# A change to a kernel

A Trainium2 kernel in raw Bass. Each change is traced through the code before it is run; then its result is given, and at the end why.

## The inputs

The reference program's inputs, by name, type and shape:

~~~text
L0_attn_hidden_states: float32 [1, 4096, 256]
L0_attn_Wq: float32 [256, 512]
L0_attn_Wk: float32 [256, 512]
L0_attn_Wv: float32 [256, 512]
L0_attn_Wbeta: float32 [256, 64]
L0_attn_Wtg: float32 [256, 64]
L0_attn_mode_logits: float32 [8, 8]
L0_attn_log_decay: float32 [8, 8]
L0_attn_omega_log_scale: float32 [8, 8]
L0_attn_Wg: float32 [256, 512]
L0_attn_Wo: float32 [512, 256]
L0_ffn_Wr: float32 [256, 8]
L0_ffn_br: float32 [8]
L0_ffn_W1: float32 [8, 256, 1024]
L0_ffn_b1: float32 [8, 1024]
L0_ffn_W2: float32 [8, 1024, 256]
L0_ffn_b2: float32 [8, 256]
L0_c: float32 [1, 256]
L0_wmod: float32 [256, 1536]
~~~

## The kernel

This version passes the check below. Parts that the changes do not touch are left out, as marked.

~~~python
from contextlib import ExitStack
import numpy as np
import concourse.bass as bass
from concourse import mybir
F32 = mybir.dt.float32
U32 = mybir.dt.uint32
ALU = mybir.AluOpType
ACT = mybir.ActivationFunctionType
AX = mybir.AxisListType.X
P = 128
T = 4096
D = 256
KC = D // P
H, M, DK = 8, 8, 64
FR = DK // 2
C = 32
NT = T // P
NC = P // C
Q = 16
HQ = Q // 2
HH = H // 2
E, HID, TOPK = 8, 1024, 2
# ... lines 23 to 30 left out
ROUND0 = 1.5 * 2.0 ** 23
# ... lines 32 to 44 left out
    before = (k[:, None] < k[None, :]).astype(f)
# ... lines 46 to 85 left out
    turns = np.array(rows, np.float64).astype(f).reshape(-1)
# ... lines 87 to 93 left out
def build(nc, x_in, Wq, Wk, Wv, Wbeta, Wtg, mode_logits, log_decay, omega_log, Wg, Wo,
# ... lines 95 to 102 left out
    with outer, ctx:
        names = {}
        def sem(name):
            if name not in names:
                names[name] = outer.enter_context(nc.semaphore(name))
            return names[name]
        start = {
            "sync": {},
            "vector": dict.fromkeys(["xn_ready", "xn2_ready", "dve_bank_free0", "dve_bank_free1", "state_ready0", "state_ready1",
                                     "out_taken0", "out_taken1", "dvs_ready0", "dvs_ready1", "rhs_ready0", "rhs_ready1", "outT_ready", "k_rotated",
                                     "combined0", "combined1", "y_free0", "y_free1"], 1),
# ... lines 114 to 121 stand in the diff
            return value + start_of.get(name, 0)
        def raise_starts(eng, engine):
            for name, value in start[engine].items():
                eng.sem_inc(sem(name), value)
        def sbo(name, shape, dt=F32):
            return outer.enter_context(nc.sbuf_tensor(name, shape, dt))
        def sb(name, shape, dt=F32):
            return ctx.enter_context(nc.sbuf_tensor(name, shape, dt))
        banks = [outer.enter_context(nc.psum_tensor(f"bank{i}", [P, 512], F32)) for i in range(6)]
        last_two = outer.enter_context(nc.psum_tensor("last_two", [P, 2, 512], F32))
        banks += [last_two[:, 0], last_two[:, 1]]
        bank_act = banks[0:2]
        bank_dve = banks[2:4]
        bank_mem = banks[4:6]
        bank_upd = banks[6:8]
        cmat = sbo("cmat", [P, const_mat.shape[1]])
        o = 0
        ident = cmat[:, o:o + P]; o += P
# ... lines 140 to 143 left out
        before = cmat[:, o:o + P]; o += P
# ... lines 145 to 148 left out
        ones = sbo("ones", [P, P])
# ... lines 150 to 183 left out
        hT4 = sb("hT4", [P, KC, NC, 4, C])
        select = sb("select", [P, HQ, P])
# ... lines 186 to 191 stand in the diff
        w_col = sb("w_col", [P, 1])
        sg = sb("sg", [P, P])
# ... lines 194 to 200 stand in the diff
        outT = sb("outT", [P, H // 2, P])
        v_sb = sb("v_sb", [P, NC, HH * DK])
        unit = sb("unit", [P, HH, P])
# ... lines 204 to 208 left out
        tt = sb("tt", [P, NC, HQ, C])
# ... lines 210 to 212 left out
        tmp = sb("tmp", [P, 4, HQ * P])
        cos_t = sb("cos_t", [P, HQ, P])
        sin_t = sb("sin_t", [P, HQ, P])
# ... lines 216 to 222 stand in the diff
        gc_end = sb("gc_end", [P, 2, HQ, NC])
        pw = sb("pw", [P, NC, HQ, C])
        prod = sb("prod", [P, HH * P])
# ... lines 226 to 233 stand in the diff
        t_prob = t_flat.rearrange("p (i j) -> p i j", i=C)
        t_diagonal = t_flat[:, 0:C * C:C + 1]
        sq = rhs[:].rearrange("p q v -> p (q v)").rearrange("p (h t) -> p h t", h=HH)
# ... lines 237 to 241 left out
        small = tmp[:, 1, 0:40 * Q].rearrange("p (k q) -> p k q", q=Q)
        bcast64 = tmp[:, 2, 0:2 * H * M].rearrange("p (k n) -> p k n", k=2)
        c_col = tmp[:, 3, 0:KC]
# ... lines 245 to 253 stand in the diff
            def __init__(self, name, before_each):
                self.name, (self.before, self.each) = name, before_each
# ... lines 256 to 265 left out
        class Turns:
# ... lines 267 to 269 left out
            def bank(self):
                return self.k % 2
            def uses(self):
                return self.base * self.each + self.k
# ... lines 274 to 285 left out
        def _(sp):
# ... lines 287 to 309 left out
            sp.dma_start(slots_dram[0:E * CAP, :].rearrange("(a p g) d -> p a (g d)", p=P, g=8),
                         zero_row.unsqueeze(1).broadcast_to([P, 8, 2048])).then_inc(sem("slots_cleared"), 16)
            sp.wait_ge(sem("slots_cleared"), 16)
            sp.sem_inc(sem("zero_read"), 1)
# ... lines 314 to 329 left out
        def _(pe):
# ... lines 331 to 343 left out
            mm.then_inc(sem("mod_ready"), 1)
# ... lines 345 to 348 left out
            def to_act(emit):
                b, uses = to_scalar.bank(), to_scalar.uses_of_bank()
                pe.wait_ge(sem(f"act_bank_free{b}"), since(f"act_bank_free{b}", uses))
                emit(bank_act[b]).then_inc(sem("act_bank_full"), 1)
                to_scalar.next()
            def to_dve(emit):
                b, uses = to_vector.bank(), to_vector.uses_of_bank()
                pe.wait_ge(sem(f"dve_bank_free{b}"), since(f"dve_bank_free{b}", uses))
                emit(bank_dve[b]).then_inc(sem("dve_bank_full"), 1)
                to_vector.next()
# ... lines 359 to 370 left out
                def emit(b):
                    for hl in range(HH):
                        for k in range(KC):
                            mm = pe.matmul(b[:, hl * P:hl * P + P],
                                           wqk_sb[:, k, hh * HH + hl].rearrange("p s f -> p (s f)"),
                                           hT[:, k, :], start=(k == 0), stop=(k == KC - 1))
                    return mm
                to_act(emit)
            def sum_squares(u):
                pe.wait_ge(sem("squares_ready"), u + 1)
                to_act(lambda b: pe.matmul(b[:, :], same_norm, sq.rearrange("p h t -> p (h t)"), start=True, stop=True))
            def columns(n):
                pe.wait_ge(sem("spread_ready"), n + 1)
                def emit(b):
                    for c in range(NC):
                        mm = pe.matmul(b[:, c * 2 * Q:(c + 1) * 2 * Q],
                                       xg[:, c].rearrange("p a j -> p (a j)"), of_quad, start=True, stop=True)
                    return mm
                to_dve(emit)
            def rows(group):
                for b4 in range(2):
                    def emit(b):
                        for ql in range(4):
                            mm = pe.matmul(b[:, ql * P:ql * P + P], select[:, b4 * 4 + ql, :], row_group[:, group, :],
                                           start=True, stop=True)
                        return mm
                    to_dve(emit)
            def replicate(u, quarters, to):
                pe.wait_ge(sem("unit_ready"), u + 1)
                for s in quarters:
# ... lines 401 to 406 stand in the diff
                def emit(b):
                    for q in range(HQ):
                        for r in range(2):
                            for s in SIDES:
                                mm = pe.matmul(b[s, q * 2 * C:(q + 1) * 2 * C], ke[:, c, r, q, s],
                                               kq[:, r, q, :, c * C:c * C + C], start=(r == 0), stop=(r == 1))
                    return mm
                to_dve(emit)
            def values(u, hh):
                pe.wait_ge(sem("hT4_ready"), (u - hh) + 2)
                for c2 in range(2):
                    def emit(b):
                        for c in range(2):
                            for k in range(KC):
                                mm = pe.matmul(b[:, c * HH * DK:(c + 1) * HH * DK],
                                               hT4[:, k, 2 * c2 + c].rearrange("p m j -> p (m j)"),
                                               wv_sb[:, k, hh * HH * DK:(hh + 1) * HH * DK],
                                               start=(k == 0), stop=(k == KC - 1))
                        return mm
                    to_act(emit)
            def out_gate(n):
                def emit(b):
                    for hp in range(H // 2):
                        for k in range(KC):
                            mm = pe.matmul(b[:, hp * P:hp * P + P], wg_sb[:, k, hp * P:hp * P + P], hT[:, k, :],
                                           start=(k == 0), stop=(k == KC - 1))
                    return mm
                to_act(emit)
            def memory_read(v, hh, c):
                vc = 4 * v + c
                for g in range(2):
                    pe.wait_ge(sem(f"state_ready{g}"), since(f"state_ready{g}", vc))
                    pe.wait_ge(sem(f"dv_ready{g}"), since(f"dv_ready{g}", vc))
                    pe.wait_ge(sem(f"out_taken{g}"), since(f"out_taken{g}", vc))
                    for q in range(4 * g, 4 * g + 4):
                        for r in range(2):
                            for s in SIDES:
                                mm = pe.matmul(bank_mem[g][s, q % 4 * DK:q % 4 * DK + DK], ke[:, c, r, q, s],
                                               state[:, hh * HQ + q, r, :], start=(r == 0), stop=(r == 1))
                    mm.then_inc(sem(f"ks_full{g}"), 1)
            def out_bank(g, side):
                return bank_mem[g][SIDES[side], 4 * DK:4 * DK + C]
            def corrections(v, hh, c):
# ... lines 450 to 459 stand in the diff
                            for side in range(2):
                                q = 4 * g + 2 * side + j
                                mm = pe.matmul(out_bank(g, side), state[:, hh * HQ + q, r, :], qg[:, r, q, c * C:c * C + C],
                                               start=(j == 0 and r == 0), stop=False)
                    mm.then_inc(sem(f"dv_full{g}"), 1)
            def update_and_outputs(v, c):
                vc = 4 * v + c
                for g in range(2):
                    pe.wait_ge(sem(f"dvs_ready{g}"), since(f"dvs_ready{g}", vc + 1))
                    pe.wait_ge(sem("kte_ready"), vc + 1)
                    for q in range(4 * g, 4 * g + 4):
                        for r in range(2):
                            for s in SIDES:
                                mm = pe.matmul(bank_upd[g][s, (q % 4) * P + r * DK:(q % 4) * P + r * DK + DK],
                                               kte[:, r, q, s], dvs[:, q, :], start=True, stop=True)
                    mm.then_inc(sem(f"upd_full{g}"), 1)
                    pe.wait_ge(sem(f"dv_ready{g}"), since(f"dv_ready{g}", vc + 1))
                    pe.wait_ge(sem("pw_ready"), since("pw_ready", v + 1))
# ... lines 478 to 481 left out
                    mm.then_inc(sem(f"out_full{g}"), 1)
            def project_out(t):
                pe.wait_ge(sem("outT_ready"), since("outT_ready", 8 * t + 8))
                def emit(b):
                    for hp in range(H // 2):
                        mm = pe.matmul(b[:, 0:D], outT[:, hp, :], wo_sb[:, hp, :], start=(hp == 0), stop=(hp == 3))
                    return mm
                to_dve(emit)
            def route(t):
# ... lines 491 to 494 left out
                def logits(b):
                    for k in range(KC):
                        mm = pe.matmul(b[:, 0:E], h2T[:, k, :], wr_sb[:, k, :], start=(k == 0), stop=(k == KC - 1))
                    return mm
                to_dve(logits)
            def rank_choices(t):
                pe.wait_ge(sem("chosen_ready"), t + 1)
                def ranks(b):
# ... lines 503 to 508 stand in the diff
                project(n, hh)
            def half(n, hh, first=False, last=False):
                u = 2 * n + hh
                v = u - 1
                vh = 1 - hh
# ... lines 514 to 544 left out
                    project_out(n - 1)
                values(u, hh)
# ... lines 547 to 560 stand in the diff
                to_scalar.enter_loop(n)
                to_vector.enter_loop(n)
                half(n, 1)
# ... lines 564 to 575 left out
        def _(act):
# ... lines 577 to 579 left out
            act.activation(rho[0:H * M], ld_col[0:H * M], ACT.Sigmoid, scale=-1.0).then_inc(sem("rho_ready"), 1)
# ... lines 581 to 585 left out
            turns = Turns(*ACT_TURNS)
            def take(emit, free=True):
                b, uses = turns.bank(), turns.uses_of_bank()
                act.wait_ge(sem("act_bank_full"), turns.uses() + 1)
                emit(bank_act[b]).then_inc(sem(f"act_bank_free{b}"), 1)
                act.wait_ge(sem(f"act_bank_free{b}"), since(f"act_bank_free{b}", uses + 1))
                turns.next()
            def tile_front(n):
                for k in range(KC):
                    b = turns.bank()
                    act.wait_ge(sem("act_bank_full"), turns.uses() + 1)
                    act.activation(hT[:, k, :], bank_act[b][:, 0:P], ACT.Identity,
                                   scale=mod_col[:, 1, k:k + 1], bias=mod_col[:, 0, k:k + 1]).then_inc(sem("hT_ready"), 1)
                    take(lambda b: act.activation(
                        hT4[:, k], b[:, 0:P].rearrange("p (c j) -> p c j", c=NC).unsqueeze(2).broadcast_to([P, NC, 4, C]),
                        ACT.Identity, scale=mod_col[:, 1, k:k + 1], bias=mod_col[:, 0, k:k + 1]))
# ... lines 602 to 631 stand in the diff
                    act.activation(gb[0:64, :], sg[0:64, :], ACT.Ln).then_inc(sem("g_ready"), 1)
                take(lambda b: act.activation(rn[:].rearrange("p h t -> p (h t)"), b[:, :], ACT.Ln, bias=eps_l2[:]))
                act.activation(rn[:], rn[:], ACT.Exp, scale=-0.5).then_inc(sem("rn_root"), 1)
                if hh == 0:
                    act.wait_ge(sem("g_summed"), n + 1)
                    act.activation(ew[0:64, :], gb[0:64, :], ACT.Exp).then_inc(sem("eg_raw"), 1)
            def expand_ke(v, c):
                for m in range(4):
                    s = slice(32 * m, 32 * m + 32)
                    ins = act.activation(ke[s, c, :, :, 32 * m:32 * m + 32].rearrange("p r q j -> p (r q) j"),
# ... lines 642 to 648 stand in the diff
                if not first:
                    act.wait_ge(sem("state_ready1"), since("state_ready1", 4 * v + 4))
                for b in range(2):
                    act.activation(last_two[:, b], zero[:].broadcast_to([P, 512]), ACT.Copy).then_inc(sem("inverse_cleared"), 1)
# ... lines 653 to 661 stand in the diff
                act.activation(cos_t[:], sin_t[:], ACT.Abs).then_inc(sem("abs_ready"), 1)
                act.wait_ge(sem("abs_ready"), u + 1)
# ... lines 664 to 671 stand in the diff
                    if s == 0 and not first:
# ... lines 673 to 675 left out
                act.sem_inc(sem("replicated"), 1)
                act.wait_ge(sem("dec_arg"), u + 1)
                act.activation(dec[:], dec[:], ACT.Exp).then_inc(sem("dec_ready"), 1)
# ... lines 679 to 686 stand in the diff
                    act.wait_ge(sem("upd_full1"), since("upd_full1", 4 * v + 3))
# ... lines 688 to 694 stand in the diff
                if hh == 0 and not first:
# ... lines 696 to 701 left out
                act.sem_inc(sem("v_ready"), 1)
                if hh == 0:
                    if not first:
# ... lines 705 to 712 stand in the diff
                    roots(*after(n, hh))
                if hh == 0 and not first:
                    gap(n - 1)
                if not first:
# ... lines 717 to 724 stand in the diff
                                                  scale=mod_col[:, 3, k:k + 1], bias=mod_col[:, 2, k:k + 1]))
                act.sem_inc(sem("h2T_ready"), 1)
# ... lines 727 to 733 stand in the diff
                turns.enter_loop(n)
                half(n, 1)
                half(n + 1, 0)
                turns.leave_loop(NT - 1)
# ... lines 738 to 744 stand in the diff
            act.activation(stat2[:, 8:9], stat2[:, 7:8], ACT.Sqrt, bias=eps_ln[:]).then_inc(sem("std2_ready"), 1)
# ... lines 746 to 748 left out
        def _(dve):
            raise_starts(dve, "vector")
            def vec(ins, name, value):
                ins.then_inc(sem(name), 1)
                dve.wait_ge(sem(name), since(name, value))
            pre = [0]
            def lp(ins):
                pre[0] += 1
                vec(ins, "v_setup", pre[0])
# ... lines 758 to 856 left out
            lp(dve.tensor_single_scalar(acc.bitcast(U32), acc.bitcast(U32), 0x7F800000, ALU.bitwise_and))
# ... lines 858 to 863 stand in the diff
            lp(dve.tensor_copy(expert_id[:], cmat[:, o_id:o_id + 2 * E].rearrange("p (a e) -> p a e", a=2)))
            lp(dve.tensor_copy(dropped_at[:], cmat[:, o_id + 2 * E:o_id + 2 * E + 2]))
            lp(dve.memset(ew[:], 0.0))
# ... lines 867 to 869 left out
            turns = Turns(*DVE_TURNS)
            def ln(ins):
                ins.then_inc(sem("v_chain"), 1)
                dve.wait_ge(sem("v_chain"), steps.next())
            def full():
                dve.wait_ge(sem("dve_bank_full"), turns.uses() + 1)
                return bank_dve[turns.bank()]
            def free(ins):
                b, uses = turns.bank(), turns.uses_of_bank()
                ins.then_inc(sem(f"dve_bank_free{b}"), 1)
                dve.wait_ge(sem(f"dve_bank_free{b}"), since(f"dve_bank_free{b}", uses + 1))
                turns.next()
            tm = [tmp[:, i].rearrange("p (q t) -> p q t", q=HQ) for i in range(4)]
            def tile_stats(n):
                dve.wait_ge(sem("x_in"), 16 * n + 16)
                ln(dve.bn_stats(stat[:, 0:6], xt[:]))
                dve.sem_inc(sem("dve_held"), 1)
# ... lines 887 to 892 left out
            def clip_decays(n):
                dve.wait_ge(sem("sg_ready"), n + 1)
                dve.wait_ge(sem("rho_ready"), 1)
                ln(dve.tensor_copy(gb[64:128, :], sg[64:128, :]))
                vec(dve.tensor_scalar(sg[0:64, :], sg[0:64, :], rho[0:64], 1e-6, ALU.mult, ALU.max), "tg_clipped", n + 1)
# ... lines 898 to 904 stand in the diff
                vec(dve.tensor_scalar(ew[0:64, :], ew[0:64, :], w_col[0:64], None, ALU.mult), "eg_ready", n + 1)
            def angle_parts(n, hh, steps_):
                om = omega[:, hh * HQ:hh * HQ + HQ].unsqueeze(2).broadcast_to([P, HQ, P])
                for i in steps_:
                    if i == 0:
                        dve.wait_ge(sem("q_rotated"), since("q_rotated", 2 * n + hh))
# ... lines 911 to 915 left out
                    elif i == 3:
                        ln(dve.tensor_tensor(tm[0], tm[0], tm[1], ALU.subtract))
                    elif i == 4:
# ... lines 919 to 933 stand in the diff
            def take_columns():
                b = full()
                free(dve.tensor_copy(col[:].rearrange("p c a q -> p (c a q)"), b[:, 0:NC * 2 * Q]))
            def decays(u, hh, b4):
                b = full()
                s4 = slice(4 * b4, 4 * b4 + 4)
# ... lines 940 to 952 left out
            def rotate_keys(u, steps_):
                k1, k2 = bank_dve[turns.bank()], bank_dve[1 - turns.bank()]
                for i in steps_:
                    if i == 0:
                        dve.wait_ge(sem("dve_bank_full"), turns.uses() + 2)
# ... lines 958 to 982 left out
            def queries_for_memories(u):
                dve.wait_ge(sem("q_rotated"), since("q_rotated", u + 1))
                for b4 in range(2):
                    b = full()
                    s4 = slice(4 * b4, 4 * b4 + 4)
                    bv = b[:].rearrange("p (q t) -> p q t", q=4)
                    ln(dve.tensor_tensor(qg[:, 0, s4], kq[:, 0, s4, 1, :], bv, ALU.mult))
                    free(dve.tensor_tensor(qg[:, 1, s4], kq[:, 1, s4, 1, :], bv, ALU.mult))
                dve.sem_inc(sem("qg_ready"), 1)
            def chunk_systems(u, c):
                b = full()
# ... lines 994 to 1000 stand in the diff
                for j in range(C - 1):
                    for do in meanwhile.get(j, ()):
                        do()
                    rows, cols = C - 1 - j, j + 1
                    pr = prod[:, 0:rows * cols].rearrange("p (i c) -> p i c", c=cols)
                    below = t_prob[:, j + 1:C, 0:cols]
# ... lines 1007 to 1014 stand in the diff
                if c == 0:
                    dve.wait_ge(sem("eg_col_ready"), v + 1)
                    dve.wait_ge(sem("v_ready"), v + 1)
                    dve.wait_ge(sem("gc_end_ready"), v + 1)
                for g in range(2):
                    dve.wait_ge(sem(f"ks_full{g}"), since(f"ks_full{g}", vc + 1))
# ... lines 1021 to 1026 left out
            def decayed_corrections(v, hh, c):
                vc = 4 * v + c
                for g in range(2):
                    of = slice(4 * g, 4 * g + 4)
                    dve.wait_ge(sem(f"dv_full{g}"), vc + 1)
                    vec(dve.tensor_tensor(dvs[:, of], bank_mem[g][:, 0:4 * DK].rearrange("p (q v) -> p q v", q=4),
                                          dec_end[:, hh, of, c].unsqueeze(2).broadcast_to([P, 4, DK]), ALU.mult), f"dvs_ready{g}", vc + 1)
            def update_memories(v, hh, c):
# ... lines 1035 to 1051 stand in the diff
                dve.wait_ge(sem("xr_in"), 16 * t + 16)
                free(dve.tensor_tensor(xr[:], b[:, 0:D], xr[:], ALU.add))
                dve.sem_inc(sem("x1_ready"), 1)
                ln(dve.bn_stats(stat2[:, 0:6], xr[:]))
                dve.sem_inc(sem("dve_held"), 1)
                vec(dve.bn_aggr(stat2[:, 6:8], stat2[:, 0:6]), "var2_ready", t + 1)
            def second_norm(t):
                dve.wait_ge(sem("std2_ready"), t + 1)
                ln(dve.reciprocal(stat2[:, 9:10], stat2[:, 8:9]))
                dve.wait_ge(sem("rows_sent"), since("rows_sent", t))
                vec(dve.tensor_scalar(xn2[:], xr[:], stat2[:, 6:7], stat2[:, 9:10], ALU.subtract, ALU.mult), "xn2_ready", t + 1)
            def choose(t):
                b = full()
                free(dve.tensor_tensor(lg[:], b[:, 0:E], br_row[:], ALU.add))
                dve.sem_inc(sem("dve_held"), 1)
                ln(dve.max(top[:], lg[:]))
                dve.sem_inc(sem("dve_held"), 1)
# ... lines 1069 to 1097 left out
            def half(n, hh, first=False, last=False):
                u = 2 * n + hh
                v = u - 1
                vh = 1 - hh
                n2, hh2 = after(n, hh)
                def memories(step, c):
# ... lines 1104 to 1118 stand in the diff
                decays(u, hh, 0)
                memories(update_memories, 1)
# ... lines 1121 to 1146 left out
                dve.sem_inc(sem("pw_raw"), 1)
# ... lines 1148 to 1151 left out
                meanwhile = {}
                if hh == 1 and not last:
# ... lines 1154 to 1160 stand in the diff
            tile_norm(0)
            clip_decays(0)
# ... lines 1163 to 1168 stand in the diff
                turns.enter_loop(n)
                half(n, 1)
# ... lines 1171 to 1183 left out
        def _(pool):
            raise_starts(pool, "gpsimd")
            def vec(ins, name, value):
                ins.then_inc(sem(name), 1)
# ... lines 1188 to 1202 stand in the diff
                ins.then_inc(sem("g_chain"), 1)
                pool.wait_ge(sem("g_chain"), steps.next())
            tm = [tmp[:, i].rearrange("p (q t) -> p q t", q=HQ) for i in range(4)]
# ... lines 1206 to 1211 left out
            def scatter(t):
                pool.wait_ge(sem("slots_ready"), t + 1)
                pool.wait_ge(sem("slots_cleared"), 16)
                for k in range(TOPK):
                    pool.sem_inc(sem("pool_held"), 1)
                    pool.indirect_dma_start(out=slots_dram, out_offset=bass.IndirectOffsetOnAxis(ap=scatter_at[:, k:k + 1], axis=0),
# ... lines 1218 to 1237 stand in the diff
                    of = slice(32 * g, 32 * g + 32)
                    pool.sem_inc(sem("pool_held"), 1)
                    ln(pool.tensor_copy(row_group[of, g, :], gb[of, :]))
                pool.wait_ge(sem("eg_ready"), n + 1)
                for g in range(2):
                    of = slice(32 * g, 32 * g + 32)
# ... lines 1244 to 1255 stand in the diff
                ln(pool.tensor_tensor(r3, q2, si, ALU.mult))
                ln(pool.tensor_tensor(kq[:, 0, :, 1, :], tm[2], tm[3], ALU.add))
# ... lines 1258 to 1277 stand in the diff
                half(n, 1)
                half(n + 1, 0)
# ... lines 1280 to 1320 left out
        def _(pool):
            with pool.Fori(0, E // 2) as i:
                for k in range(NBLK):
# ... lines 1324 to 1327 left out
                    pool.sem_inc(sem(f"y_stored{k % 2}"), 1)
        @block2.tensor
        def _(pe):
            pe.wait_ge(sem("b1_in"), 16)
            pe.transpose(bank_t[0][:, 0:E * NHT], b1_in[:], ident[0:E * NHT, 0:E * NHT]).then_inc(sem("b1_turned"), 1)
            pe.wait_ge(sem("b1_ready"), 1)
            with pe.Fori(0, E // 2) as i:
                def turn_rows(k):
                    pe.wait_ge(sem(f"rows_in{k % 2}"), 16 * (2 * i + k // 2 + 1))
                    for kc in range(KC):
# ... lines 1338 to 1341 left out
                        mm.then_inc(sem("first_turned" if kc == 0 else f"rows_turned{k % 2}"), 1)
                for k in range(NBLK):
# ... lines 1344 to 1351 left out
                    for ht in range(NHT):
# ... lines 1353 to 1357 left out
                        mm.then_inc(sem("hid_full"), 1)
# ... lines 1359 to 1362 left out
                    for t in range(TT_):
# ... lines 1364 to 1367 left out
                        mm.then_inc(sem("y_full"), 1)
                    if k % NB == NB - 1:
                        pe.wait_ge(sem("y_full"), (j + 1) * TT_)
                        pe.sem_inc(sem(f"w_used{e2}"), 1)
        @block2.scalar
        def _(act):
            act.wait_ge(sem("b1_turned"), 1)
            act.activation(b1_sb[:].rearrange("p e a -> p (e a)"), bank_t[0][:, 0:E * NHT], ACT.Copy).then_inc(sem("b1_ready"), 1)
# ... lines 1376 to 1479 left out
        args.append(nc.dram_tensor(name, a.shape, _mybir.dt.from_np(a.dtype), kind="ExternalInput").ap())
# ... lines 1481 to 1484 left out
~~~

## The check

Each version is built for the chip and then run in the instruction-level simulator with its race detector on. The run must end, and the outputs must be finite and agree with the reference within bounds. A version can fail by a data race, a semaphore race, a deadlock, NaN or inf, wrong values, a read of memory that it has not written, or a refusal by the build. The simulator fills memory that was never written with NaN and refuses most reads of bytes that still belong to an earlier tile. The race detector takes semaphore waits and drains, with what follows from them, as order. Queue order serves between TensorE's matmuls and transposes, except in the row-tile case below; on another engine it does not order a compute instruction's write after an earlier compute instruction's read, whatever the distance. It also counts as data races, when nothing orders them, two engines on one PSUM bank and 32-partition quadrant, reads included; two matmuls from different row tiles of one tiling mode into one bank and quadrant; and two Pool instructions in which different Q7 cores both read or both write the same 16 partitions, the cores being counted from each operand's start partition. A wait on an engine's compute instruction covers its earlier compute instructions. Most reads of SBUF or PSUM bytes last written under another tensor's name are refused, padding included.

## Change 1, to the kernel above

~~~diff
--- before.py
+++ after.py
@@ -114,8 +114,8 @@
             "tensor": dict.fromkeys(["ks_full0", "ks_full1", "upd_full0", "upd_full1", "out_full0", "out_full1", "rows_turned0", "rows_turned1",
                                      "w_used0", "w_used1"], 1),
             "scalar": dict.fromkeys(["act_bank_free0", "act_bank_free1", "hid_ready0", "hid_ready1",
-                                     "hid_ready2", "hid_ready3", "xT_ready0", "xT_ready1", "rn_root", "dv_ready0", "dv_ready1"], 1),
-            "gpsimd": dict.fromkeys(["q_rotated", "pw_ready", "rows_sent", "y_stored0", "y_stored1"], 1),
+                                     "hid_ready2", "hid_ready3", "xT_ready0", "xT_ready1", "rn_root", "dv_ready0", "dv_ready1", "pw_ready"], 1),
+            "gpsimd": dict.fromkeys(["q_rotated", "rows_sent", "y_stored0", "y_stored1"], 1),
         }
         start_of = {name: value for of in start.values() for name, value in of.items()}
         def since(name, value):
@@ -186,6 +186,7 @@
         pos = sb("pos", [P, P])
         omega = sb("omega", [P, Q])
         turn = sb("turn", [P, 6, Q])
+        turn_mat = sb("turn_mat", [P, 6, Q, C])
         rho = sb("rho", [P, 1])
         w_row = sb("w_row", [P, H * M])
         w_quad = sb("w_quad", [P, Q])
@@ -194,7 +195,6 @@
         gb = sb("gb", [P, P])
         ew = sb("ew", [P, P])
         row_group = sb("row_group", [P, 6, P])
-        xg = sb("xg", [P, NC, 4, C])
         col = sb("col", [P, NC, 2, Q])
         eg_col = sb("eg_col", [P, 2, NC, HQ])
         gateT = sb("gateT", [P, H // 2, P])
@@ -216,7 +216,6 @@
         kq = sb("kq", [P, 2, HQ, 2, P])
         ke = sb("ke", [P, NC, 2, HQ, P])
         kte = sb("kte", [P, 2, HQ, P])
-        te = sb("te", [P, HQ, P])
         qg = sb("qg", [P, 2, HQ, P])
         dec = sb("dec", [P, HQ, NC, C])
         bd = sb("bd", [P, HQ, NC, C])
@@ -226,8 +225,7 @@
         state = sb("state", [P, Q, 2, DK])
         rhs = sb("rhs", [P, HQ, DK])
         dv = sb("dv", [P, HQ, DK])
-        low, low2 = (kq[:].rearrange("p r q s t -> p (r q s t)")[:, i * HQ * P:(i + 1) * HQ * P].rearrange("p (q t) -> p q t", q=HQ)
-                     for i in range(2))
+        xg = tmp[:, 3, 0:4 * P].rearrange("p (c m j) -> p c m j", c=NC, m=4)
         at = cos_t[:].rearrange("p q t -> p (q t)").rearrange("p (c q i) -> p c q i", c=NC, q=HQ)
         a_prob = bd[:].rearrange("p q c i -> p (q c) i")
         t_flat = last_two[:].rearrange("p b x -> p (b x)")
@@ -245,9 +243,9 @@
         ld_col = tmp[:, 3, 8:9]
         N_LOADS = 19
         ACT_TURNS = (12, 18)
-        DVE_TURNS = (13, 28)
-        V_STEPS = (95, 220)
-        G_STEPS = (29, 34)
+        DVE_TURNS = (21, 36)
+        V_STEPS = (101, 222)
+        G_STEPS = (11, 16)
         def after(n, hh):
             return (n, 1) if hh == 0 else (n + 1, 0)
         class Steps:
@@ -401,6 +399,7 @@
                     to(lambda b: pe.matmul(b[:, :], spread[:, s, :], unit[:].rearrange("p h t -> p (h t)"),
                                                start=True, stop=True))
             SIDES = (slice(0, 64), slice(64, 128))
+            MODES = tuple(slice(32 * m, 32 * m + 32) for m in range(4))
             def gram(u, c):
                 pe.wait_ge(sem("q_rotated"), since("q_rotated", u + 1))
                 pe.wait_ge(sem("ke_ready"), 4 * u + c + 1)
@@ -450,10 +449,11 @@
                 vc = 4 * v + c
                 for g in range(2):
                     pe.wait_ge(sem(f"rhs_ready{g}"), since(f"rhs_ready{g}", vc + 1))
-                    pe.wait_ge(sem("te_ready"), vc + 1)
+                    pe.wait_ge(sem("tt_ready"), v + 1)
+                    pe.sem_inc(sem("pe_held"), 1)
                     for q in range(4 * g, 4 * g + 4):
-                        for s in SIDES:
-                            pe.matmul(bank_mem[g][s, q % 4 * DK:q % 4 * DK + DK], te[:, q, s], rhs[:, q, :], start=True, stop=True)
+                        for s in MODES:
+                            pe.matmul(bank_mem[g][s, q % 4 * DK:q % 4 * DK + DK], tt[s, c, q, :], rhs[s, q, :], start=True, stop=True)
                     pe.wait_ge(sem("qg_ready"), v + 1)
                     for j in range(2):
                         for r in range(2):
@@ -503,6 +503,19 @@
                     pe.matmul(b[:, 0:E], before, chosen[:, 2, :], start=True, stop=True)
                     return pe.matmul(b[:, E:2 * E], ones[:], chosen[:, 2, :], start=True, stop=True)
                 to_dve(ranks)
+            def turn_sums(u, hh, b4):
+                pe.wait_ge(sem("parts_ready"), u + 1)
+                for kind in range(2):
+                    def emit(b):
+                        pe.sem_inc(sem("pe_held"), 1)
+                        for ql in range(4):
+                            q = 4 * b4 + ql
+                            for i, part in enumerate((1, 2, 0)):
+                                for s in MODES:
+                                    mm = pe.matmul(b[s, ql * P:ql * P + P], turn_mat[s, 2 * i + kind, hh * HQ + q, :],
+                                                   tmp[s, part, q * P:q * P + P], start=(i == 0), stop=(i == 2))
+                        return mm
+                    to_dve(emit)
             def front(n, hh):
                 if hh == 0:
                     tile_front(n)
@@ -547,14 +560,18 @@
                 if hh == 0:
                     out_gate(n)
                 if not last:
+                    turn_sums(u + 1, 1 - hh, 0)
                     front(*after(n, hh))
                 if hh == 0 and not first:
                     route(n - 1)
                 if not last:
+                    turn_sums(u + 1, 1 - hh, 1)
                     sum_squares(u + 1)
                 if hh == 0 and not first:
                     rank_choices(n - 1)
             front(0, 0)
+            turn_sums(0, 0, 0)
+            turn_sums(0, 0, 1)
             sum_squares(0)
             half(0, 0, first=True)
             with pe.Fori(0, NT - 1) as n:
@@ -602,30 +619,34 @@
                     act.sem_inc(sem("hT4_ready"), 1)
                 take(lambda b: act.activation(sg[:], b[:, 0:P], ACT.Sigmoid))
                 act.sem_inc(sem("sg_ready"), 1)
-            def expand_te(v, c):
-                for m in range(4):
-                    s = slice(32 * m, 32 * m + 32)
-                    ins = act.activation(te[s, :, 32 * m:32 * m + 32], tt[s, c, :, :], ACT.Copy)
-                ins.then_inc(sem("te_ready"), 1)
             def expand_kte(v, c):
                 for m in range(4):
                     s = slice(32 * m, 32 * m + 32)
                     ins = act.activation(kte[s, :, :, 32 * m:32 * m + 32].rearrange("p r q f -> p (r q) f"),
                                          kt[s, :, :, c * C:c * C + C].rearrange("p r q f -> p (r q) f"), ACT.Copy)
                 ins.then_inc(sem("kte_ready"), 1)
-            def take_dv(v, c):
+            def take_dv(v, vh, c):
+                act.wait_ge(sem("gc_end_ready"), v + 1)
                 for g in range(2):
+                    act.wait_ge(sem(f"dv_full{g}"), 4 * v + c + 1)
+                    for q in range(4 * g, 4 * g + 4):
+                        ins = act.activation(state[:, vh * HQ + q], state[:, vh * HQ + q], ACT.Copy, scale=gc_end[:, vh, q, c:c + 1])
+                    ins.then_inc(sem(f"state_faded{g}"), 1)
                     act.wait_ge(sem(f"dvs_ready{g}"), since(f"dvs_ready{g}", 4 * v + c + 1))
                     act.wait_ge(sem(f"out_full{g}"), since(f"out_full{g}", 4 * v + c))
                     act.activation(dv[:, 4 * g:4 * g + 4, :].rearrange("p q v -> p (q v)"), bank_mem[g][:, 0:4 * DK], ACT.Copy
                                    ).then_inc(sem(f"dv_ready{g}"), 1)
-            def front(n, hh):
+            def front(n, hh, v, first):
                 if hh == 0:
                     act.wait_ge(sem("var_ready"), n + 1)
                     act.activation(stat[:, 8:9], stat[:, 7:8], ACT.Sqrt, bias=eps_ln[:]).then_inc(sem("std_ready"), 1)
                     tile_front(n)
+                b = bank_act[turns.bank()]
+                act.wait_ge(sem("act_bank_full"), turns.uses() + 1)
+                if not first:
+                    act.wait_ge(sem("dv_full1"), 4 * v + 4)
+                act.activation(sq.rearrange("p h t -> p (h t)"), b[:, :], ACT.Square).then_inc(sem("squares_ready"), 1)
                 take(lambda b: act.activation(unit[:].rearrange("p h t -> p (h t)"), b[:, :], ACT.Copy))
-                act.sem_inc(sem("raw_ready"), 1)
             def roots(n, hh):
                 if hh == 0:
                     act.wait_ge(sem("tg_clipped"), n + 1)
@@ -642,7 +663,6 @@
                                          kq[s, :, :, 0, c * C:c * C + C].rearrange("p r q j -> p (r q) j"), ACT.Copy)
                 ins.then_inc(sem("ke_ready"), 1)
             def next_expansions(v, c):
-                expand_te(v, c)
                 act.wait_ge(sem("upd_full1"), since("upd_full1", 4 * v + c))
                 expand_kte(v, c)
             def clear_inverse(v, first):
@@ -653,9 +673,9 @@
             def half(n, hh, first=False, last=False):
                 u = 2 * n + hh
                 v = u - 1
-                if not first:
-                    take_dv(v, 0)
-                    expand_te(v, 1)
+                vh = 1 - hh
+                if not first:
+                    take_dv(v, vh, 0)
                     act.wait_ge(sem("upd_full1"), since("upd_full1", 4 * v + 1))
                     expand_kte(v, 1)
                 act.wait_ge(sem("turns_ready"), u + 1)
@@ -664,8 +684,7 @@
                 act.activation(sin_t[:], sin_t[:], ACT.Sin, scale=TWO_PI).then_inc(sem("sin_ready"), 1)
                 act.activation(cos_t[:], cos_t[:], ACT.Sin, scale=-TWO_PI, bias=half_pi[:]).then_inc(sem("cos_ready"), 1)
                 if not first:
-                    take_dv(v, 1)
-                    expand_te(v, 2)
+                    take_dv(v, vh, 1)
                     act.wait_ge(sem("k_rotated"), since("k_rotated", u))
                     act.wait_ge(sem("q_rotated"), since("q_rotated", u))
                 for s in range(2):
@@ -679,8 +698,7 @@
                 act.activation(gc_end[:, hh], gc_end[:, hh], ACT.Exp).then_inc(sem("gc_end_ready"), 1)
                 act.activation(eg_col[:, hh], col[:, :, 0, hh * HQ:hh * HQ + HQ], ACT.Exp).then_inc(sem("eg_col_ready"), 1)
                 if not first:
-                    take_dv(v, 2)
-                    expand_te(v, 3)
+                    take_dv(v, vh, 2)
                 act.wait_ge(sem("k_rotated"), since("k_rotated", u + 1))
                 expand_ke(u, 0)
                 if not first:
@@ -688,7 +706,7 @@
                     expand_kte(v, 3)
                 expand_ke(u, 1)
                 if not first:
-                    take_dv(v, 3)
+                    take_dv(v, vh, 3)
                 expand_ke(u, 2)
                 expand_ke(u, 3)
                 clear_inverse(v, first)
@@ -705,8 +723,12 @@
                         act.wait_ge(sem("out_taken1"), since("out_taken1", 4 * v + 4))
                     take(lambda b: act.activation(gateT[:].rearrange("p a t -> p (a t)"), b[:, :], ACT.Sigmoid))
                     act.sem_inc(sem("gateT_ready"), 1)
+                act.wait_ge(sem("pw_raw"), u + 1)
+                for q in range(HQ):
+                    ins = act.activation(pw[:, :, q, :], pw[:, :, q, :], ACT.Copy, scale=w_quad[:, hh * HQ + q:hh * HQ + q + 1])
+                ins.then_inc(sem("pw_ready"), 1)
                 if not last:
-                    front(*after(n, hh))
+                    front(*after(n, hh), v, first)
                 if hh == 0 and not first:
                     route(n - 1)
                 if not last:
@@ -717,8 +739,6 @@
                     act.wait_ge(sem("upd_full1"), since("upd_full1", 4 * v + 4))
                 act.wait_ge(sem("kt_ready"), u + 1)
                 expand_kte(u, 0)
-                act.wait_ge(sem("tt_ready"), u + 1)
-                expand_te(u, 0)
             def route(t):
                 for k in range(KC):
                     take(lambda b: act.activation(h2T[:, k, :], b[:, 0:P], ACT.Identity,
@@ -727,7 +747,7 @@
             def gap(t):
                 act.wait_ge(sem("gap_ready"), t + 1)
                 act.activation(rt[:, 1, 0:1], rt[:, 0, 0:1], ACT.Exp).then_inc(sem("gap_exp"), 1)
-            front(0, 0)
+            front(0, 0, -1, True)
             roots(0, 0)
             half(0, 0, first=True)
             with act.Fori(0, NT - 1) as n:
@@ -738,7 +758,7 @@
             half(NT - 1, 1, last=True)
             v = 2 * NT - 1
             for c in range(NC):
-                take_dv(v, c)
+                take_dv(v, 1, c)
                 if c < NC - 1:
                     next_expansions(v, c + 1)
             act.wait_ge(sem("var2_ready"), NT)
@@ -858,6 +878,11 @@
             look_up(acc, turn_tab[:, 0], [turn_tab[:, 1 + i] for i in range(6)], [turn[:, i, :] for i in range(6)], NEXP)
             lp(dve.reciprocal(er, acc))
             tt2(omega[:], omega[:], er, ALU.mult)
+            for m in range(4):
+                s = slice(32 * m, 32 * m + 32)
+                lp(dve.tensor_tensor(turn_mat[s].rearrange("p i q f -> p (i q) f"),
+                                     turn[s].rearrange("p i q -> p (i q)").unsqueeze(2).broadcast_to([32, 6 * Q, C]),
+                                     ident[s, s].unsqueeze(1).broadcast_to([32, 6 * Q, C]), ALU.mult))
             lp(dve.tensor_copy(pos[:], pos0))
             lp(dve.memset(ke[:], 0.0))
             lp(dve.memset(count[:], 0.0))
@@ -898,7 +923,7 @@
             def sum_decays(n):
                 dve.wait_ge(sem("g_ready"), n + 1)
                 vec(dve.tensor_tensor_scan(gb[0:64, :], restart[0:64, :], gb[0:64, :], 0.0, ALU.mult, ALU.add), "g_summed", n + 1)
-                vec(dve.tensor_tensor(xg[:], gb[:].rearrange("p (c j) -> p c j", c=NC).unsqueeze(2).broadcast_to([P, NC, 4, C]),
+                vec(dve.tensor_tensor(xg, gb[:].rearrange("p (c j) -> p c j", c=NC).unsqueeze(2).broadcast_to([P, NC, 4, C]),
                                       of_mode.unsqueeze(1).unsqueeze(3).broadcast_to([P, NC, 4, C]), ALU.mult), "spread_ready", n + 1)
             def weigh_decays(n):
                 dve.wait_ge(sem("eg_raw"), n + 1)
@@ -919,15 +944,22 @@
                         ln(dve.tensor_scalar(tm[2], tm[0], ROUND23, -ROUND23, ALU.add, ALU.add))
                     else:
                         vec(dve.tensor_tensor(tm[0], tm[0], tm[2], ALU.subtract), "parts_ready", 2 * n + hh + 1)
-            def turns_mod_1(u):
-                dve.wait_ge(sem("turns_summed"), u + 1)
-                ln(dve.tensor_scalar(cos_t[:], tm[3], ROUND0, -ROUND0, ALU.add, ALU.add))
-                ln(dve.tensor_tensor(tm[3], tm[3], cos_t[:], ALU.subtract))
-            def add_low_turns(u):
-                ln(dve.tensor_tensor(tm[3], tm[3], low, ALU.add))
-                ln(dve.tensor_scalar(tm[2], tm[3], ROUND0, -ROUND0, ALU.add, ALU.add))
-            def turns_end(u):
-                vec(dve.tensor_tensor(sin_t[:], tm[3], tm[2], ALU.subtract), "turns_ready", u + 1)
+            def turns_mod_1(u, b4):
+                s4 = slice(4 * b4, 4 * b4 + 4)
+                whole = prod[:].rearrange("p (q t) -> p q t", q=4)
+                b = full()
+                bv = b[:].rearrange("p (q t) -> p q t", q=4)
+                ln(dve.tensor_scalar(whole, bv, ROUND0, -ROUND0, ALU.add, ALU.add))
+                free(dve.tensor_tensor(sin_t[:, s4], bv, whole, ALU.subtract))
+                b = full()
+                bv = b[:].rearrange("p (q t) -> p q t", q=4)
+                free(dve.tensor_tensor(sin_t[:, s4], bv, sin_t[:, s4], ALU.add))
+                ln(dve.tensor_scalar(whole, sin_t[:, s4], ROUND0, -ROUND0, ALU.add, ALU.add))
+                ins = dve.tensor_tensor(sin_t[:, s4], sin_t[:, s4], whole, ALU.subtract)
+                if b4 == 0:
+                    ln(ins)
+                else:
+                    vec(ins, "turns_ready", u + 1)
             def unit_length(u):
                 dve.wait_ge(sem("rn_root"), since("rn_root", u + 1))
                 vec(dve.tensor_tensor(unit[:], unit[:], rn[:], ALU.mult), "unit_ready", u + 1)
@@ -994,7 +1026,7 @@
                 bv = b[:].rearrange("p (q s i) -> p q s i", q=HQ, s=2)
                 ln(dve.tensor_tensor(at[:, c], bv[:, :, 0, :], bd[:, :, c, :], ALU.mult))
                 free(dve.tensor_tensor(pw[:, c], bv[:, :, 1, :], dec[:, :, c, :], ALU.mult))
-            def solve(u, hh, first, meanwhile={}):
+            def solve(u, hh, meanwhile={}):
                 ln(dve.transpose(a_prob, at.rearrange("p c q i -> p i (c q)")))
                 dve.wait_ge(sem("inverse_cleared"), 2 * u + 2)
                 ln(dve.transpose(t_diagonal.rearrange("p (c q) -> p c q", c=NC), col[:, :, 1, hh * HQ:hh * HQ + HQ]))
@@ -1007,8 +1039,6 @@
                     ln(dve.tensor_tensor(pr, a_prob[:, j + 1:C, j:j + 1].broadcast_to([P, rows, cols]),
                                          t_prob[:, j:j + 1, 0:cols].broadcast_to([P, rows, cols]), ALU.mult))
                     ln(dve.tensor_tensor(below, below, pr, ALU.subtract))
-                if not first:
-                    dve.wait_ge(sem("te_ready"), 4 * u)
                 vec(dve.transpose(tt[:].rearrange("p c q i -> p i (c q)"), t_prob), "tt_ready", u + 1)
             def right_sides(v, hh, c):
                 vc = 4 * v + c
@@ -1035,17 +1065,12 @@
                 vc = 4 * v + c
                 for g in range(2):
                     dve.wait_ge(sem(f"upd_full{g}"), since(f"upd_full{g}", vc + 1))
-                    for q in range(4 * g, 4 * g + 4):
-                        sv = state[:, hh * HQ + q].rearrange("p r v -> p (r v)")
-                        ins = dve.scalar_tensor_tensor(sv, sv, gc_end[:, hh, q, c:c + 1],
-                                                       bank_upd[g][:, (q % 4) * P:(q % 4) * P + P], ALU.mult, ALU.add)
-                        if q % 4 < 3:
-                            ins.then_inc(sem("state_part"), 1)
-                    vec(ins, f"state_ready{g}", vc + 1)
+                    dve.wait_ge(sem(f"state_faded{g}"), vc + 1)
+                    sv = state[:, hh * HQ + 4 * g:hh * HQ + 4 * g + 4].rearrange("p q r v -> p (q r v)")
+                    vec(dve.tensor_tensor(sv, bank_upd[g][:, :], sv, ALU.add), f"state_ready{g}", vc + 1)
                     dve.wait_ge(sem(f"out_full{g}"), since(f"out_full{g}", vc + 1))
                     vec(dve.tensor_tensor(outT[:, 2 * hh + g, c * C:c * C + C], bank_mem[g][:, 4 * DK:4 * DK + C],
                                           gateT[:, 2 * hh + g, c * C:c * C + C], ALU.mult), f"out_taken{g}", vc + 1)
-                dve.wait_ge(sem("state_part"), 6 * (vc + 1))
                 dve.sem_inc(sem("outT_ready"), 1)
             def residual(t):
                 b = full()
@@ -1104,15 +1129,12 @@
                     if not first:
                         step(v, vh, c)
                 memories(right_sides, 0)
-                turns_mod_1(u)
                 memories(decayed_corrections, 0)
-                add_low_turns(u)
                 if hh == 0:
                     take_columns()
                 if hh == 1:
                     dve.wait_ge(sem("gateT_ready"), n + 1)
                 memories(update_memories, 0)
-                turns_end(u)
                 unit_length(u)
                 memories(right_sides, 1)
                 memories(decayed_corrections, 1)
@@ -1154,7 +1176,10 @@
                     meanwhile.update({8: [lambda: clip_decays(n2)], 16: [lambda: sum_decays(n2)], 24: [lambda: weigh_decays(n2)]})
                 if hh == 0 and not first:
                     meanwhile[12] = [lambda: choose(n - 1)]
-                solve(u, hh, first, meanwhile)
+                if not last:
+                    meanwhile[4] = [lambda: turns_mod_1(u + 1, 0)]
+                    meanwhile[20] = [lambda: turns_mod_1(u + 1, 1)]
+                solve(u, hh, meanwhile)
                 if hh == 0 and not first:
                     slots(n - 1)
             tile_stats(0)
@@ -1163,6 +1188,8 @@
             sum_decays(0)
             weigh_decays(0)
             angle_parts(0, 0, range(6))
+            turns_mod_1(0, 0)
+            turns_mod_1(0, 1)
             half(0, 0, first=True)
             with dve.Fori(0, NT - 1) as n:
                 steps.enter_loop(n)
@@ -1188,15 +1215,14 @@
                 pool.wait_ge(sem(name), since(name, value))
             pool.wait_ge(sem("setup_done"), 1)
             vec(pool.memset(kte[:], 0.0), "clear_step", 1)
-            vec(pool.memset(te[:], 0.0), "clear_step", 2)
-            vec(pool.memset(ones[:], 1.0), "clear_step", 3)
+            vec(pool.memset(ones[:], 1.0), "clear_step", 2)
             for i in range(4):
                 vec(pool.tensor_copy(select[32 * i:32 * i + 32].rearrange("p q (m j) -> p (q m) j", j=C),
                                      ident[32 * i:32 * i + 32, 32 * i:32 * i + 32].unsqueeze(2).broadcast_to([32, 4 * HQ, C])),
-                    "clear_step", 4 + i)
+                    "clear_step", 3 + i)
             vec(pool.tensor_copy(spread[:].rearrange("p s (m f) -> p s m f", m=4),
-                                 ident.rearrange("p (s f) -> p s f", s=4).unsqueeze(2).broadcast_to([P, 4, 4, FR])), "clear_step", 8)
-            vec(pool.memset(row_group[:], 0.0), "clear_step", 9)
+                                 ident.rearrange("p (s f) -> p s f", s=4).unsqueeze(2).broadcast_to([P, 4, 4, FR])), "clear_step", 7)
+            vec(pool.memset(row_group[:], 0.0), "clear_step", 8)
             pool.sem_inc(sem("cleared"), 1)
             steps = Steps("g_chain", G_STEPS)
             def ln(ins):
@@ -1218,20 +1244,6 @@
                                             in_=xn2[:], in_offset=None).then_inc(sem("scattered"), 16)
                 pool.wait_ge(sem("scattered"), 32 * (t + 1))
                 pool.sem_inc(sem("rows_sent"), 1)
-            def over_t(a):
-                return a.unsqueeze(2).broadcast_to([P, HQ, P])
-            def turns_part(u, hh, first_table, into):
-                for i, part in enumerate((tm[1], tm[2], tm[0])):
-                    table = turn[:, first_table + 2 * i, hh * HQ:hh * HQ + HQ]
-                    ln(pool.tensor_tensor(low2 if i else into, part, over_t(table), ALU.mult))
-                    if i == 1:
-                        ln(pool.tensor_tensor(into, into, low2, ALU.add))
-                return pool.tensor_tensor(into, into, low2, ALU.add)
-            def low_turns(n, hh):
-                pool.wait_ge(sem("parts_ready"), 2 * n + hh + 1)
-                ln(turns_part(2 * n + hh, hh, 1, low))
-            def high_turns(n, hh):
-                vec(turns_part(2 * n + hh, hh, 0, tm[3]), "turns_summed", 2 * n + hh + 1)
             def group_rows(n):
                 pool.wait_ge(sem("g_summed"), n + 1)
                 for g in range(4):
@@ -1244,12 +1256,8 @@
                     pool.sem_inc(sem("pool_held"), 1)
                     ln(pool.tensor_copy(row_group[of, 4 + g, :], ew[of, :]))
                 pool.sem_inc(sem("groups_ready"), 1)
-            def squares(u):
-                pool.wait_ge(sem("raw_ready"), u + 1)
-                vec(pool.tensor_tensor(sq, unit[:], unit[:], ALU.mult), "squares_ready", u + 1)
             def half(n, hh, first=False, last=False):
                 u = 2 * n + hh
-                q0 = hh * HQ
                 pool.wait_ge(sem("replicated"), u + 1)
                 pool.wait_ge(sem("cos_ready"), u + 1)
                 ln(pool.tensor_tensor(r2, q1, co, ALU.mult))
@@ -1258,20 +1266,11 @@
                 ln(pool.tensor_tensor(r2, q2, co, ALU.mult))
                 ln(pool.tensor_tensor(r3, q1, si, ALU.mult))
                 vec(pool.tensor_tensor(kq[:, 1, :, 1, :], tm[2], tm[3], ALU.subtract), "q_rotated", u + 1)
-                pool.wait_ge(sem("pw_raw"), u + 1)
-                vec(pool.tensor_tensor(pw[:], pw[:], w_quad[:, q0:q0 + HQ].unsqueeze(1).unsqueeze(3).broadcast_to([P, NC, HQ, C]), ALU.mult), "pw_ready", u + 1)
-                if not last:
-                    low_turns(*after(n, hh))
-                    squares(u + 1)
-                    high_turns(*after(n, hh))
-                    if hh == 1:
-                        group_rows(n + 1)
+                if not last and hh == 1:
+                    group_rows(n + 1)
                 if hh == 0 and not first:
                     scatter(n - 1)
-            squares(0)
             group_rows(0)
-            low_turns(0, 0)
-            high_turns(0, 0)
             half(0, 0, first=True)
             with pool.Fori(0, NT - 1) as n:
                 steps.enter_loop(n)
~~~

### Trace

1. Hunks in order.
- Starts: `pw_ready` moves from gpsimd to scalar.
- Buffers: `turn_mat` [128,6,16,32] is added. `te`, `low` and `low2` are removed. `xg` becomes a view of `tmp[:, 3, 0:512]`.
- Constants: `DVE_TURNS`, `V_STEPS` and `G_STEPS` change.
- PE: `corrections` uses 32x32 tiles of `tt` and `rhs`. `turn_sums` is new and is placed in `half` and in the prologue.
- ACT: `expand_te` is removed. `take_dv` fades `state`, `front` writes `sq`, and `pw` is scaled here.
- DVE: builds `turn_mat`. `turns_mod_1` reads PSUM, the state update is one add per group, and `te_ready` and `state_part` waits go.
- Pool: loses the turn products, the squares and the `pw` product. `clear_step` is renumbered.

2. Step constants. Each unit of `turns_mod_1` has 3 `ln` for b4=0 and 2 for b4=1, so 5, against 2+2 before. The loop goes 220+2 = 222. The prologue goes 95-4+10 = 101. Pool drops 5+4 = 9 per unit: 34-18 = 16 and 29-18 = 11. DVE turns gain 4 per unit: 28+8 = 36 and 13+8 = 21. All match. `clear_step` runs 1, 2, 3..6, 7, 8, also consistent.

3. Space. `turn_mat` adds 12288 B per partition, while `te` frees 4096 and `xg` 2048, so growth is 6144 B. The allocation list is partly left out, so no total can be formed.

4. `xg` in `tmp` part 3. Could Pool's `r3` overwrite it before PE reads it? `take_columns` waits for the columns bank and precedes `unit_length`, whose `unit_ready` gates `replicate`. ACT then raises `replicated`, and Pool waits on it. The other direction closes with DVE's `q_rotated` wait in `queries_for_memories`. At setup, `ld_col` shares the part, and `clip_decays` waits `rho_ready`.

5. `corrections`. Each tile reads rows 32m and writes PSUM quadrant m, so no two row tiles share a bank and quadrant. The Trainium skill's PSUM page scopes a `first_mm` clear to one bank and the written quadrants. Each `tt` product is finished with start and stop together, so later clears lose nothing. The block-diagonal `te` gave the same values. On `tt` reuse: DVE passes `dv_full1 >= 4v+4` in `decayed_corrections(v,·,3)` before `solve(u)`, because `inverse_cleared` itself depends on `state_ready1` at 4v+4. The removed `te_ready` wait is therefore covered.

6. State fade. Does ACT write `state` while PE reads it? ACT waits `dv_full{g}`, which follows both the memory-read and output matmuls on that group. DVE waits `state_faded{g}` before adding `bank_upd[g]`, and the 4x2x64 = 512 layout matches. `gc_end` is covered by `gc_end_ready` before the fade and by `state_faded` before a later overwrite.

7. `sq` in `rhs`. ACT waits `dv_full1 >= 4v+4`, so PE has finished reading `rhs`. DVE's next `right_sides` waits `ks_full`, which PE raises after `sum_squares`. These accesses are ordered.

8. `pw` on ACT follows `pw_raw`. ACT has already done `take_dv(v,·,3)`, all `expand_ke` and `clear_inverse` by then, so the printed producers for DVE are in place.

9. Steady-state bank order. For hh=0, PE issues turn sums 0 (two banks), logits, turn sums 1 (two), ranks. DVE takes them at j=4, j=12, j=20 and in `slots`. That matches. For hh=1, the decays at 8, 16 and 24 need ACT `roots`. Its squares bank comes after `turn_sums(...,1)`, whose `parts_ready` has no printed call in the dictionary `meanwhile`; the `angle_parts` calls in `half` are among omitted lines.

10. Prologue of PE. The printed order is `front(0, 0)`, `turn_sums(0, 0, 0)`, `turn_sums(0, 0, 1)`, `sum_squares(0)`. The first line of `turn_sums` is `pe.wait_ge(sem("parts_ready"), u + 1)`, so PE waits for `parts_ready >= 1` before it can issue `sum_squares(0)`. Who raises it? Only the last step of `angle_parts`: `vec(..., "parts_ready", 2 * n + hh + 1)`. `parts_ready` is in no start dictionary, so it begins at 0.

11. Prologue of DVE. The order is `clip_decays(0)`, `sum_decays(0)`, `weigh_decays(0)`, `angle_parts(0, 0, range(6))`, then both `turns_mod_1`. `weigh_decays(0)` begins with `dve.wait_ge(sem("eg_raw"), n + 1)`, so it needs `eg_raw >= 1` before DVE reaches `angle_parts`. `eg_raw` has no start value either.

12. Prologue of ACT. `front(0, 0, -1, True)` consumes the front banks and raises `squares_ready`. Then `roots(0, 0)` waits `tg_clipped >= 1` (met), writes `gb` and raises `g_ready`. Next it does `take(... rn ..., b, ACT.Ln ...)`. That take waits for `act_bank_full` at one more than the fills already taken. The next ACT-bank fill on PE is exactly `sum_squares(0)`, since `turn_sums` goes through `to_dve`. Only after that take come `g_summed` and the `Exp` that raises `eg_raw`.

13. Values when everything stops: `g_ready` = 1, `g_summed` = 1, `spread_ready` = 1, `squares_ready` = 1, `eg_raw` = 0, `parts_ready` = 0. PE waits on DVE for `parts_ready`. DVE waits on ACT for `eg_raw`. ACT waits on PE for the squares bank. Can Pool break the ring? It runs `group_rows(0)`, which needs `eg_ready` from `weigh_decays(0)` and so waits too. It raises none of the three semaphores.

14. Was the ring present before? Previously PE went from `front(0, 0)` straight to `sum_squares(0)`, needing only `squares_ready` from Pool's first call. Then ACT could raise `eg_raw` and DVE could go on to the angles. The two inserted prologue calls close the cycle. In the loop the parts are computed in an earlier portion of the half, so the prologue is where it is met.

15. Weighing. The moved accesses traced above are ordered, and the step counts agree. The three-way wait in the prologue does not depend on timing or data and occurs before the first `half`. The forecast is that the run stops there with PE, DVE and ACT each waiting on the next.

Verdict before the run: it deadlocks (chance of passing: 3 in 100).

### Result

The version deadlocked.

~~~text
DeadlockException: Deadlock detected!
simulate(): machine quiescent with 15 timeline(s) still parked — deadlock:
  Core 0: DVE waits for ACT, ACT waits for PE, PE waits for DVE.
  The program has branches, so an instruction said to be still to come may never run.
  Core 0: DVE is stuck at I-5375 (TensorScalarPtr, kernel.py:930): eg_r
~~~

## Trying a fix

Steps 10 to 13 found this ring. The message puts DVE at line 930, in `weigh_decays`, on a name cut to `eg_r`, likely `eg_raw`. `sum_squares(0)` uses no turn sums, so issuing it first removes the edge from PE to `parts_ready` that the change added.

~~~diff
--- before.py
+++ after.py
@@ -571,7 +571,7 @@
                     rank_choices(n - 1)
             front(0, 0)
+            sum_squares(0)
             turn_sums(0, 0, 0)
             turn_sums(0, 0, 1)
-            sum_squares(0)
             half(0, 0, first=True)
             with pe.Fori(0, NT - 1) as n:
~~~

ACT raises `squares_ready` in `front`, so PE can fill the bank that `roots(0, 0)` takes; `eg_raw` then frees DVE to raise `parts_ready`. The squares use an ACT bank and the turn sums use DVE banks, so each ring keeps its order and no step count moves. The rest of the change has not run yet: a space, race or value fault in the new state fade, turn sums or `xg` view may still appear, though the printed accesses look ordered. Chance of passing: 74 in 100.

The patched version passed the check.

The run confirms the reorder: the ring is gone, and build, memory, races and values pass in the simulator; the patched version was not run on a chip. The patch cures the fault, dropping no wait and adding none. It gives up only the place of the turn sums ahead of the first squares in the PE prologue. No run tested the other hunks alone, so none is proven by itself.

## Why change 1 failed

The deciding rule comes from the code: each engine's waits stand in its own program order, and three of them form a cycle. The Trainium skill's page on debugging hangs lists unsatisfiable semaphore waits as a cause of kernel hangs, so a chip would hang too (not run). Before the change, the PE prologue had no wait on the angle parts ahead of the squares.

The trace in hindsight. The forecast was right. Steps 10 to 12 decided it. Recounted, the constants 101, 222, 11, 16, 21 and 36 hold, as does the growth of 6144 B.

Step 9 is false in "the decays at 8, 16 and 24 need ACT `roots`": `clip_decays` at 8 waits `sg_ready`, which ACT raises before `roots`, and `rho_ready` from setup. Of the three, 16 (`g_ready`) and 24 (`eg_raw`) need `roots`.

Steps 4, 7, 9 and 14 lean on left-out lines: the call sites of `queries_for_memories`, `memory_read` and the loop's `angle_parts`, and the body of `slots`, whose call is printed but whose take of the ranks bank is not. The patched version, which keeps these lines, settles those doubts for the check only.

To carry over. When a producer call with a new wait is inserted in a prologue, follow each engine's prologue from that wait: check that whatever raises it does not depend, directly or through other engines, on work the same queue issues only later. A loop order that works does not show that the prologue does.
